# A change to a kernel

A Trainium2 kernel in Tile. Each change is traced through the code before it is run; then its result is given, and at the end why.

## The reference

~~~python
import numpy as np
import jax
import jax.numpy as jnp
def _softmax(x, axis=-1):
    return jax.nn.softmax(x, axis=axis)
def _gelu(x):
    return jax.nn.gelu(x, approximate=True)
def _silu(x):
    return jax.nn.silu(x)
def _sigmoid(x):
    return jax.nn.sigmoid(x)
def _layernorm(x, axis=-1, eps=1e-05):
    m = jnp.mean(x, axis=axis, keepdims=True)
    v = jnp.var(x, axis=axis, keepdims=True)
    return (x - m) / jnp.sqrt(v + eps)
def _scatter_add(tgt, idx, src, axis=0):
    return tgt.at[idx].add(src)
def _segment_sum(src, seg, n):
    return jax.ops.segment_sum(src, seg, n)
kernel_name = 'mk_cond_resid_d1_seqx_r4_d36b50'
def setup_inputs(seed: int=0):
    np.random.seed(seed)
    _w = jnp.asarray
    def _rec_inputs():
        import jax
        import jax.numpy as jnp
        _rk = jax.random.key(seed)
        x = -0.0005207 + 1.001 * jax.random.normal(jax.random.fold_in(_rk, 1), (8, 512, 256), jnp.float32)
        _lenS = 512 - jax.random.randint(jax.random.fold_in(_rk, 7), (8,), 0, max(1, 512 // 4) + 1, jnp.int32)
        _lenS2 = 512 - jax.random.randint(jax.random.fold_in(_rk, 8), (8,), 0, max(1, 512 // 4) + 1, jnp.int32)
        fside_Bx8_0 = jax.random.uniform(jax.random.fold_in(_rk, 11), (8, 8), jnp.float32, 0.0, 0.556406)
        condB_sharedgateprob = jax.random.uniform(jax.random.fold_in(_rk, 12), (8,), jnp.float32, 0.0, 0.794948)
        return (x, fside_Bx8_0, condB_sharedgateprob)
    x, fside_Bx8_0, condB_sharedgateprob = _rec_inputs()
    def _L0_cond_setup():
        import jax, jax.numpy as jnp
        import numpy as np
        E, B, S, D, F = (8, 2, 256, 256, 1024)
        key = jax.random.key(seed)
        ks = jax.random.split(key, 9)
        sc_d = 1.0 / np.sqrt(D)
        sc_f = 1.0 / np.sqrt(F)
        hidden_states = jax.random.normal(ks[0], (B, S, D), dtype=jnp.float32)
        gating_probs = jax.nn.softmax(jax.random.normal(ks[1], (B, E), dtype=jnp.float32), axis=-1)
        shared_gate_prob = jax.nn.sigmoid(jax.random.normal(ks[2], (B, 1), dtype=jnp.float32))
        Wg = jax.random.normal(ks[3], (E, D, F), dtype=jnp.float32) * sc_d
        Wu = jax.random.normal(ks[4], (E, D, F), dtype=jnp.float32) * sc_d
        Wd = jax.random.normal(ks[5], (E, F, D), dtype=jnp.float32) * sc_f
        Sg = jax.random.normal(ks[6], (D, F), dtype=jnp.float32) * sc_d
        Su = jax.random.normal(ks[7], (D, F), dtype=jnp.float32) * sc_d
        Sd = jax.random.normal(ks[8], (F, D), dtype=jnp.float32) * sc_f
        return {'hidden_states': hidden_states, 'gating_probs': gating_probs, 'shared_gate_prob': shared_gate_prob, 'Wg': Wg, 'Wu': Wu, 'Wd': Wd, 'Sg': Sg, 'Su': Su, 'Sd': Sd}
    _L0_cond_all = _L0_cond_setup()
    _L0_cond_in = {k: v for k, v in _L0_cond_all.items() if k in ('Wg', 'Wu', 'Wd', 'Sg', 'Su', 'Sd')}
    del _L0_cond_all
    return {'x': x, 'fside_Bx8_0': fside_Bx8_0, 'condB_sharedgateprob': condB_sharedgateprob, 'L0_cond_Wg': _L0_cond_in['Wg'], 'L0_cond_Wu': _L0_cond_in['Wu'], 'L0_cond_Wd': _L0_cond_in['Wd'], 'L0_cond_Sg': _L0_cond_in['Sg'], 'L0_cond_Su': _L0_cond_in['Su'], 'L0_cond_Sd': _L0_cond_in['Sd']}
def reference(x, fside_Bx8_0, condB_sharedgateprob, L0_cond_Wg, L0_cond_Wu, L0_cond_Wd, L0_cond_Sg, L0_cond_Su, L0_cond_Sd):
    import jax
    import jax.numpy as jnp
    def _L0_cond_ref(hidden_states, gating_probs, shared_gate_prob, Wg, Wu, Wd, Sg, Su, Sd):
        import jax, jax.numpy as jnp
        import numpy as np
        E, B, S, D, F = (8, 2, 256, 256, 1024)
        h = hidden_states
        g = jnp.einsum('bsd,edf->ebsf', h, Wg)
        u = jnp.einsum('bsd,edf->ebsf', h, Wu)
        expert_outs = jnp.einsum('ebsf,efd->ebsd', jax.nn.silu(g) * u, Wd)
        expert_output = jnp.einsum('be,ebsd->bsd', gating_probs, expert_outs)
        shared = jnp.einsum('bsf,fd->bsd', jax.nn.silu(h @ Sg) * (h @ Su), Sd)
        sg = shared_gate_prob[:, :, None]
        return (1.0 - sg) * expert_output + sg * shared
    x = x + _L0_cond_ref(x, fside_Bx8_0, condB_sharedgateprob[:, None], L0_cond_Wg, L0_cond_Wu, L0_cond_Wd, L0_cond_Sg, L0_cond_Su, L0_cond_Sd)
    return x
~~~

## The kernel

This version passes the check below.

~~~python
from contextlib import ExitStack
import concourse.bass as bass
import concourse.tile as tile
from concourse import mybir
from concourse.bass import ts
from concourse.masks import make_identity
from concourse._compat import with_exitstack
F32 = mybir.dt.float32
AF = mybir.ActivationFunctionType
ALU = mybir.AluOpType
PSUM = bass.MemoryType.PSUM
@with_exitstack
def kernel_body(
    ctx: ExitStack,
    tc: tile.TileContext,
    x: bass.AP,
    gates: bass.AP,
    shared_gate: bass.AP,
    Wg: bass.AP,
    Wu: bass.AP,
    Wd: bass.AP,
    Sg: bass.AP,
    Su: bass.AP,
    Sd: bass.AP,
    out: bass.AP,
):
    nc = tc.nc
    B, S, D = x.shape
    E, _, F = Wg.shape
    P = 128
    NT = S // P
    NE = E + 1
    NI = 4
    GRP = F // (NI * P)
    NH = B // NI
    CI = (0.0, 1.0, -1.0, 2.0)
    PAIRS = ((1, 0), (0, 2), (3, 0), (1, 2), (3, 1), (3, 2))
    OWN = (0, 1, 2, 3, 4, 5)
    const = ctx.enter_context(tc.tile_pool(name="const", bufs=1))
    wpool = ctx.enter_context(tc.tile_pool(name="w", bufs=5))
    atpool = ctx.enter_context(tc.tile_pool(name="at", bufs=3))
    upool = ctx.enter_context(tc.tile_pool(name="u", bufs=3))
    xpool = ctx.enter_context(tc.tile_pool(name="xp", bufs=4))
    vpool = ctx.enter_context(tc.tile_pool(name="v", bufs=3))
    bpool = ctx.enter_context(tc.tile_pool(name="b", bufs=2))
    ppool = ctx.enter_context(tc.tile_pool(name="p", bufs=6))
    ddpool = ctx.enter_context(tc.tile_pool(name="dd", bufs=8))
    hpool = ctx.enter_context(tc.tile_pool(name="h", bufs=11))
    sumpool = ctx.enter_context(tc.tile_pool(name="sum", bufs=8))
    tpool = ctx.enter_context(tc.tile_pool(name="t", bufs=2))
    apool = ctx.enter_context(tc.tile_pool(name="ap", bufs=1))
    zpool = ctx.enter_context(tc.tile_pool(name="z", bufs=6))
    spool = ctx.enter_context(tc.tile_pool(name="s", bufs=4))
    dpool = ctx.enter_context(tc.tile_pool(name="d", bufs=2))
    iopool = ctx.enter_context(tc.tile_pool(name="io", bufs=2))
    dram = ctx.enter_context(
        tc.tile_pool(name="dram", bufs=1, space=bass.MemoryType.DRAM)
    )
    ps_g = ctx.enter_context(tc.tile_pool(name="ps_g", bufs=3, space=PSUM))
    ps_o = ctx.enter_context(tc.tile_pool(name="ps_o", bufs=1, space=PSUM))
    ident = const.tile([P, P], F32, name="ident")
    make_identity(nc, ident)
    gp = nc.gpsimd
    ve = nc.vector
    def weights(e):
        return (Wg[e], Wu[e], Wd[e]) if e < E else (Sg, Su, Sd)
    coef = const.tile([P, NE, B], F32, name="coef")
    gt = const.tile([P, B, E], F32, name="gt")
    sgt = const.tile([P, B], F32, name="sgt")
    def load_gates():
        nc.scalar.dma_start(
            gt.rearrange("p b e -> p (b e)"),
            gates.rearrange("b e -> (b e)").partition_broadcast(P),
        )
        nc.scalar.dma_start(sgt, shared_gate.partition_broadcast(P))
    def make_coef():
        rest = const.tile([P, B], F32, name="rest")
        gp.tensor_scalar(rest, sgt, -1.0, 1.0, ALU.mult, ALU.add)
        for e in range(E):
            gp.tensor_tensor(coef[:, e, :], gt[:, :, e], rest, ALU.mult)
        gp.tensor_copy(coef[:, E, :], sgt)
    scratch = {}
    back = {}
    made = []
    xhub = {}
    turned = [False, False]
    po_next = [0]
    held = [False, False]
    def new_po(name, turns=False):
        k = po_next[0]
        if held[k]:
            k = 1 - k
        if not turns:
            po_next[0] = 1 - k
        return ps_o.tile([P, S], F32, tag=f"po{k}", name=name), k
    def turn(bank, blocks):
        for t, block in enumerate(blocks):
            nc.tensor.transpose(bank[:, ts(t, P)], block, ident)
    def load_rows(pool, tag, b):
        rows = []
        for c in range(2):
            t = pool.tile([P, 2, D], F32, tag=tag, name=f"xin{b}_{c}")
            nc.sync.dma_start(
                t, x[b].rearrange("(p t) d -> p t d", t=NT)[:, 2 * c : 2 * c + 2, :]
            )
            rows.append(t)
        return rows
    def turn_x(h, pool, tag, loaded=None):
        rows = loaded or [load_rows(pool, tag, NI * h)]
        for i in range(NI):
            xt = xpool.tile([P, 2, S], F32, tag="x", name=f"x{h}_{i}")
            for n_, k in enumerate((0, 1) if CI[i] == 0.0 else (1, 0)):
                pt, n = new_po(f"ptx{h}_{i}_{k}", h > 0)
                turn(pt, [rows[i][t // 2][:, t % 2, ts(k, P)] for t in range(NT)])
                turned[n] = True
                if k == 1:
                    nc.scalar.copy(xt[:, 1], pt)
                elif CI[i] == 0.0:
                    ve.tensor_copy(xt[:, 0], pt)
                else:
                    ve.scalar_tensor_tensor(
                        xt[:, 0], xt[:, 1], -CI[i], pt, ALU.mult, ALU.add
                    )
                if n_ == 1:
                    xhub[h, i] = xt
                    if len(rows) < NI:
                        rows.append(load_rows(pool, tag, NI * h + i + 1))
                yield
    def make_forms(h, p):
        i, j = PAIRS[p]
        d = CI[i] - CI[j]
        v, b0, b1 = (
            zpool.tile([P, S], F32, tag="z", name=f"f{k}{h}_{p}") for k in range(3)
        )
        ve.tensor_sub(v, xhub[h, i][:, 0], xhub[h, j][:, 0])
        if d != 1.0:
            ve.tensor_scalar(v, v, 1.0 / d, None, ALU.mult)
        ve.tensor_add(b0, v, xhub[h, j][:, 1])
        gp.tensor_tensor(b1, v, xhub[h, i][:, 1], ALU.add)
        made.append((h, p, (v, b0, b1)))
    def store_made():
        for h, p, tiles in made:
            scratch[h, p] = dram.tile([P, 3, S], F32, tag=f"xs{h}_{p}", name=f"xs{h}_{p}")
            for k, t in enumerate(tiles):
                nc.sync.dma_start(scratch[h, p][:, k], t)
        made.clear()
    def x_difference(u, p):
        i, j = PAIRS[p]
        v = vpool.tile([P, S], F32, tag="v", name=f"v{u.name}_{p}")
        if (u.h, p) not in scratch:
            d = CI[i] - CI[j]
            ve.tensor_sub(v, xhub[u.h, i][:, 0], xhub[u.h, j][:, 0])
            if d != 1.0:
                ve.tensor_scalar(v, v, 1.0 / d, None, ALU.mult)
        else:
            nc.sync.dma_start(v, scratch[u.h, p][:, 0])
        u.V[p] = v
    def x_sums(u, p):
        i, j = PAIRS[p]
        v = u.V[p]
        b = bpool.tile([P, 2, S], F32, tag="b", name=f"b{u.name}_{p}")
        if (u.h, p) not in scratch:
            ve.tensor_add(b[:, 0], v, xhub[u.h, j][:, 1])
            gp.tensor_tensor(b[:, 1], v, xhub[u.h, i][:, 1], ALU.add)
            scratch[u.h, p] = dram.tile(
                [P, 3, S], F32, tag=f"xs{u.h}_{p}", name=f"xs{u.h}_{p}"
            )
            u.store.append((scratch[u.h, p], v, b))
        else:
            nc.sync.dma_start(b, scratch[u.h, p][:, 1:3])
        u.VB[p] = b
    def store_forms(u):
        for to, v, b in u.store:
            nc.sync.dma_start(to[:, 0], v)
            nc.sync.dma_start(to[:, 1:3], b)
        u.store = []
    def touch_banks():
        banks = [
            pool.tile([P, S], F32, tag=tag, name=f"touch{tag}{k}")
            for pool, tag, n in ((ps_g, "g0", 3), (ps_g, "g1", 3), (ps_o, "po0", 1), (ps_o, "po1", 1))
            for k in range(n)
        ]
        zero = zpool.tile([P, 2 * S], mybir.dt.bfloat16, tag="z", name="zero")[:, :S]
        ve.memset(zero, 0.0)
        warm = const.tile([P, 1], F32, name="warm")
        nc.scalar.activation(warm, ident[:, 0:1], AF.Silu)
        for bank in banks:
            nc.tensor.matmul(bank, zero[:, 0:P], zero, start=True, stop=True)
    class Unit:
        pass
    units = []
    for h in range(NH):
        for e in range(NE):
            for g in range(GRP):
                u = Unit()
                u.n, u.h, u.e, u.g = len(units), h, e, g
                u.opens = e == 0 and g == 0
                u.closes = e == NE - 1 and g == GRP - 1
                u.name = f"{h}_{e}_{g}"
                u.raw, u.at, u.U, u.W, u.V, u.VB = {}, {}, {}, {}, {}, {}
                u.Ps, u.Ds, u.f, u.bank, u.h_ = {}, {}, {}, {}, {}
                u.sg, u.rows, u.cols, u.X, u.store = {}, {}, {}, {}, []
                u.sums = []
                u.ad, u.Ud, u.Wd = {}, {}, {}
                units.append(u)
    def load_w(u, i):
        t = wpool.tile([P, 2, 2, P], F32, tag="w", name=f"w{u.name}_{i}")
        for m in range(2):
            nc.sync.dma_start(
                t[:, m],
                weights(u.e)[m][:, ts(NI * u.g + i, P)].rearrange(
                    "(k p) f -> p k f", p=P
                ),
            )
        u.raw[i] = t
    def make_at(u, i):
        raw = u.raw[i]
        if CI[i] == 0.0:
            u.at[i] = raw[:, :, 1]
            return
        t = atpool.tile([P, 2, P], F32, tag="at", name=f"at{u.name}_{i}")
        at_of(t, CI[i], raw[:, :, 0], raw[:, :, 1])
        u.at[i] = t
    def at_of(t, c, a, A):
        if c == -1.0:
            gp.tensor_tensor(t, A, a, ALU.subtract)
        else:
            gp.tensor_tensor(t, a, A, ALU.add)
            if c == 2.0:
                gp.tensor_tensor(t, t, a, ALU.add)
    def w_difference(u, p):
        i, j = PAIRS[p]
        U = upool.tile([P, 2, P], F32, tag="u", name=f"u{u.name}_{p}")
        gp.tensor_tensor(U, u.at[i], u.at[j], ALU.subtract)
        u.U[p] = U
    def w_sums(u, p):
        i, j = PAIRS[p]
        d = CI[i] - CI[j]
        W = bpool.tile([P, 2, 2, P], F32, tag="wb", name=f"wb{u.name}_{p}")
        a = [u.raw[k][:, :, 0] for k in (i, j)]
        if d != 1.0:
            for r in range(2):
                nc.scalar.mul(W[:, r], a[r], d)
                a[r] = W[:, r]
        gp.tensor_tensor(W[:, 0], u.U[p], a[0], ALU.subtract)
        gp.tensor_tensor(W[:, 1], a[1], u.U[p], ALU.subtract)
        u.W[p] = W
    def load_d(u):
        t = dpool.tile([P, NI, D], F32, tag="wd", name=f"wd{u.name}")
        r0 = NI * u.g * P
        nc.sync.dma_start(
            t, weights(u.e)[2][r0 : r0 + NI * P].rearrange("(c p) d -> p c d", p=P)
        )
        u.raw_d = t
    def make_ad(u):
        a, A = u.raw_d[:, :, 0:P], u.raw_d[:, :, P : 2 * P]
        t = dpool.tile([P, NI - 1, P], F32, tag="ad", name=f"ad{u.name}")
        for i in range(NI):
            u.ad[i] = A[:, i]
            if CI[i] != 0.0:
                u.ad[i] = t[:, i - 1]
                at_of(u.ad[i], CI[i], a[:, i], A[:, i])
        u.a2 = dpool.tile([P, NI, P], F32, tag="a2", name=f"a2{u.name}", bufs=1)
        nc.scalar.mul(u.a2, a, 2.0)
    def d_forms(u, p):
        i, j = PAIRS[p]
        lo, hi = min(i, j), max(i, j)
        U = upool.tile([P, P], F32, tag="ud", name=f"ud{u.name}_{p}", bufs=6)
        gp.tensor_tensor(U, u.ad[i], u.ad[j], ALU.subtract)
        W = upool.tile([P, 2, P], F32, tag="wd", name=f"wd{u.name}_{p}", bufs=6)
        at, d = U.unsqueeze(1).to_broadcast([P, 2, P]), CI[i] - CI[j]
        for c, a in ((2.0, u.a2), (1.0, u.raw_d)):
            if d >= c:
                gp.tensor_tensor(W, at, a[:, lo : hi + 1 : hi - lo, 0:P], ALU.subtract)
                at, d = W, d - c
        u.Ud[p] = U
        u.Wd[p] = {lo: W[:, 0], hi: W[:, 1]}
    def new_bank(u, m, name):
        return ps_g.tile([P, S], F32, tag=f"g{m}", name=f"{name}{m}_{u.name}")
    def finish(u, m, i, j, bank):
        if m == 0:
            s = spool.tile([P, S], F32, tag="sg", name=f"sg{i}{j}_{u.name}")
            nc.scalar.activation(s, bank, AF.Silu)
            u.sg[i, j] = s
        else:
            b = NI * u.h + j
            t = hpool.tile([P, S], F32, tag="h", name=f"h{i}{j}_{u.name}")
            ve.scalar_tensor_tensor(
                t, u.sg[i, j], coef[:, u.e, b : b + 1], bank, ALU.mult, ALU.mult
            )
            u.h_[i, j] = t
    def P_step(u, i, m):
        bank = new_bank(u, m, f"c{i}{i}")
        u.bank[i, i, m] = bank
        nc.tensor.matmul(
            bank, u.raw[i][:, m, 0], xhub[u.h, i][:, 0], start=True, stop=True
        )
        if i < 3:
            t = ppool.tile([P, S], F32, tag="p", name=f"P{i}{m}_{u.name}")
            nc.scalar.copy(t, bank)
            u.Ps[i, m] = t
        for p, (k, j) in enumerate(PAIRS):
            if max(k, j) == i:
                o = u.Ps[min(k, j), m]
                t = o
                if i < 3:
                    t = zpool.tile([P, S], F32, tag="z", name=f"f{k}{j}{m}_{u.name}")
                if k == i:
                    ve.tensor_sub(t, o, bank)
                else:
                    ve.tensor_sub(t, bank, o)
                u.f[p, m] = t
    def Q_step(u, i, m):
        bank = u.bank[i, i, m]
        nc.tensor.matmul(
            bank, u.at[i][:, m], xhub[u.h, i][:, 1],
            start=False, stop=True, skip_group_check=True,
        )
        finish(u, m, i, i, bank)
        t = ddpool.tile([P, S], F32, tag="dd", name=f"D{i}{m}_{u.name}")
        nc.scalar.copy(t, bank)
        u.Ds[i, m] = t
    def seed(u, p):
        i, j = PAIRS[p]
        for m in range(2):
            u.bank[j, i, m] = new_bank(u, m, f"c{j}{i}")
            nc.scalar.copy(u.bank[j, i, m], u.f[p, m])
    def R1_step(u, p, m):
        i, j = PAIRS[p]
        bank = u.bank[j, i, m]
        nc.tensor.matmul(
            bank, u.U[p][:, m], u.V[p], start=False, stop=True, skip_group_check=True
        )
        other = new_bank(u, m, f"c{i}{j}")
        u.bank[i, j, m] = other
        ve.tensor_sub(other, u.Ds[j, m], bank)
    def R_step(u, p, m, r):
        i, j = PAIRS[p] if r == 0 else PAIRS[p][::-1]
        bank = u.bank[i, j, m]
        nc.tensor.matmul(
            bank, u.W[p][:, r, m], u.VB[p][:, r],
            start=False, stop=True, skip_group_check=True,
        )
        if r == 1:
            ve.tensor_add(bank, bank, u.Ds[j, m])
        finish(u, m, i, j, bank)
    def h_sums(u, p):
        i, j = PAIRS[p]
        u.X[p] = tpool.tile([P, S], F32, tag="t", name=f"X{p}_{u.name}")
        ve.tensor_sub(u.X[p], u.h_[j, i], u.h_[i, j])
        for k, l in ((i, j), (j, i)):
            for which, n in (("rows", k), ("cols", l)):
                u.sums.append((which, n, (k, l)))
    def add_sum(u):
        which, n, at = u.sums.pop(0)
        sums = getattr(u, which)
        first = n not in sums
        if first:
            sums[n] = sumpool.tile([P, S], F32, tag="sum", name=f"{which}{n}_{u.name}")
        gp.tensor_tensor(sums[n], u.h_[n, n] if first else sums[n], u.h_[at], ALU.add)
    def flush_sums(u, which, n):
        while any(w == which and k == n for w, k, _ in u.sums):
            add_sum(u)
    combos = []
    def down(u, acc):
        def tile_of(key):
            acc[key] = apool.tile(
                [P, S], F32, tag=f"acc{key[0]}{key[1]}", name=f"acc{key[0]}{key[1]}_{u.h}"
            )
            return acc[key]
        def put(key, bank, s):
            if key not in acc:
                if s == 1.0:
                    nc.scalar.copy(tile_of(key), bank)
                else:
                    nc.scalar.mul(tile_of(key), bank, s)
            elif s == 1.0:
                ve.tensor_add(acc[key], bank, acc[key])
            elif s == -1.0:
                ve.tensor_sub(acc[key], acc[key], bank)
            else:
                ve.scalar_tensor_tensor(acc[key], bank, s, acc[key], ALU.mult, ALU.add)
        def carried(key, w, b):
            po, k = new_po(f"{key[0]}{key[1]}_{u.name}")
            seeded = key in acc and not turned[k]
            turned[k] = False
            if seeded:
                nc.scalar.copy(po, acc[key])
            nc.tensor.matmul(
                po, w, b, start=not seeded, stop=True, skip_group_check=seeded
            )
            if seeded:
                nc.scalar.copy(acc[key], po)
            else:
                put(key, po, 1.0)
        def single(key, w, b):
            po, k = new_po(f"{key[0]}{key[1]}_{u.name}")
            turned[k] = False
            nc.tensor.matmul(po, w, b, start=True, stop=True)
            return po, k
        def pair(p):
            i, j = PAIRS[p]
            d = CI[i] - CI[j]
            A, k = single(("r", p), u.Wd[p][i], u.h_[i, j])
            put(("B", j), A, 1.0)
            held[k] = True
            yield
            if p in OWN:
                carried(("S", p), u.Wd[p][j], u.h_[j, i])
            else:
                o, _ = single(("s", p), u.Wd[p][j], u.h_[j, i])
                put(("B", i), o, -1.0)
                put(("V", p), o, -1.0)
            yield
            nc.tensor.matmul(
                A, u.Ud[p], u.X[p], start=False, stop=True, skip_group_check=True
            )
            put(("V", p), A, 1.0)
            held[k] = False
            po_next[0] = 1 - k
            if u.closes:
                V, b = acc["V", p], (acc["b", i], acc["b", j])
                if p in OWN:
                    combos.append((V, -1.0, acc["S", p]))
                    combos.append((acc["B", i], -1.0, acc["S", p]))
                combos.append((b[0], 1.0 / d, V))
                combos.append((b[1], -1.0 / d, V))
            yield
        def ends_of(i):
            if CI[i] != 0.0:
                combos.append((acc["B", i], -CI[i], acc["b", i]))
            combos.append((u.h, i, acc))
        for p in range(5):
            yield from pair(p)
        for what in ("p0", "q0", 5, "q1", "p1", "q2", "p2", "q3", "p3"):
            if what == 5:
                yield from pair(5)
                continue
            i = int(what[1])
            if what[0] == "p":
                flush_sums(u, "rows", i)
                carried(("b", i), u.raw_d[:, i, 0:P], u.rows[i])
            else:
                flush_sums(u, "cols", i)
                po, _ = single(("q", i), u.ad[i], u.cols[i])
                put(("B", i), po, 1.0)
            if u.closes and what in ("q0", "p1", "p2", "p3"):
                ends_of(i)
            yield
    def combine():
        to, s, what = combos.pop(0)
        if not isinstance(s, float):
            h, i, acc = to, s, what
            for r in (0, 1):
                ends[h, i, r] = acc["bB"[r], i]
        elif s in (1.0, -1.0):
            ve.tensor_tensor(to, to, what, ALU.add if s > 0 else ALU.subtract)
        else:
            ve.scalar_tensor_tensor(to, what, s, to, ALU.mult, ALU.add)
    BACK = [(0, 1), (0, 0), (1, 1), (2, 1), (1, 0), (2, 0), (3, 1), (3, 0)]
    def block_of(a, b, r):
        return a[b].rearrange("(p t) d -> p t d", t=NT)[:, :, ts(r, P)]
    def load_back(h, i, r, pool=None, tag="io"):
        if (h, i, r) not in back:
            xr = (pool or iopool).tile([P, NT, P], F32, tag=tag, name=f"xr{h}_{i}_{r}")
            nc.sync.dma_start(xr, block_of(x, NI * h + i, r))
            back[h, i, r] = xr
        return back[h, i, r]
    def turn_back(h, i, r):
        b = NI * h + i
        block = ends.pop((h, i, r))
        xr = load_back(h, i, r)
        if h + 1 < NH:
            pt, n = new_po(f"pto{b}_{r}", True)
            turned[n] = True
        else:
            pt = ps_g.tile([P, S], F32, tag=f"g{r}", name=f"pto{b}_{r}")
        turn(pt, [block[:, ts(t, P)] for t in range(NT)])
        ve.tensor_add(xr, pt.rearrange("p (t d) -> p t d", t=NT), xr)
        nc.sync.dma_start(block_of(out, b, r), xr)
        n = BACK.index((i, r)) + 1
        if h + 1 < NH and n < len(BACK):
            load_back(h, *BACK[n])
    HUB_STEPS = [
        (what[0], int(what[1]), int(what[2]))
        for what in "Q00 Q01 P10 P11 P20 P21 Q10 Q11 Q20 Q21 P30 P31 R00 Q30 R01 Q31".split()
    ]
    def gate_up(u, nxt):
        def differences(p):
            x_difference(u, p)
            w_difference(u, p)
        def sums(p):
            x_sums(u, p)
            w_sums(u, p)
        for p, make in ((0, w_difference), (0, w_sums), (1, w_difference), (1, w_sums)):
            make(u, p)
        if u.n:
            make_at(u, 3)
        w_difference(u, 2)
        ahead = ((0, x_difference), (0, x_sums), (1, x_difference), (1, x_sums), (2, x_difference))
        if u.n:
            for p, make in ahead:
                make(u, p)
        step = 0
        for kind, i, m in HUB_STEPS:
            if kind == "P" and i == 3 and m == 0:
                seed(u, 0)
            if kind == "Q":
                Q_step(u, i, m)
            elif kind == "P":
                P_step(u, i, m)
                if u.n == 0 and m == 1 and i in (1, 3):
                    for p, make in ahead[:2] if i == 1 else ahead[2:]:
                        make(u, p)
            else:
                R1_step(u, 0, m)
            step += 1
            if step == 2 and u.n:
                make_ad(u)
            if step in (3, 5, 7, 9, 11, 13) and u.n:
                d_forms(u, (step - 3) // 2)
            yield
        if u.n == 0:
            make_ad(u)
            for p in range(len(PAIRS)):
                d_forms(u, p)
        for p in range(len(PAIRS)):
            last = p + 1 == len(PAIRS)
            if p + 3 < len(PAIRS):
                differences(p + 3)
            if nxt is not None:
                if p >= 2:
                    load_w(nxt, p - 2)
                    if p < 5:
                        make_at(nxt, p - 2)
            store_forms(u)
            if p == 5:
                store_made()
                if nxt is not None:
                    load_d(nxt)
            if not last:
                seed(u, p + 1)
            for m in range(2):
                if not last:
                    R1_step(u, p + 1, m)
                elif nxt is not None:
                    P_step(nxt, 0, m)
                yield
                for r in range(2):
                    R_step(u, p, m, r)
                    if m == 1 and r == 1:
                        h_sums(u, p)
                        if p + 2 < len(PAIRS):
                            sums(p + 2)
                    yield
    HUB = "GGD" * 8
    BLOCK = "GGDGGDGGD"
    ORDER = HUB + BLOCK * 6
    FIRST = "TGGTGGTGG" + "G" * 16 + BLOCK * 5
    TAKE = 22
    ends = {}
    since_close = 1000
    BACK_AT = (4, 7, 10, 13, 15, 18, 21, 24)
    HAND = {mybir.EngineType.PE, mybir.EngineType.Pool}
    by_hand = ExitStack()
    by_hand.enter_context(
        tc.manual_schedule(engines=HAND | {mybir.EngineType.Activation})
    )
    load_gates()
    touch_banks()
    loaded = []
    for i in range(NI):
        loaded.append(load_rows(hpool, "h", i))
        load_w(units[0], i)
    turning = turn_x(0, hpool, "h", loaded)
    for _ in range(2):
        next(turning)
    for m in range(2):
        P_step(units[0], 0, m)
    load_d(units[0])
    make_coef()
    for i in range(NI):
        make_at(units[0], i)
    behind, acc = iter(()), {}
    for u in units:
        final = u.closes
        if u.opens and u.h:
            since_close = 0
        nxt = units[u.n + 1] if u.n + 1 < len(units) else None
        g = gate_up(u, nxt)
        nG = 0
        for what in ORDER if u.n else FIRST:
            if what == "G":
                if nG == TAKE:
                    for _ in behind:
                        pass
                    if u.opens:
                        acc = {}
                    behind = down(u, acc)
                if final and nxt is not None:
                    if nG == 18:
                        turning = turn_x(u.h + 1, iopool, "io")
                    if nG >= 18 and nG % 3 == 0:
                        next(turning, None)
                    if nG in (33, 39, 45):
                        make_forms(u.h + 1, (nG - 33) // 6)
                    if nG in (39, 45, 51):
                        store_made()
                if nG > TAKE and nG % 2 == 0 and len(u.sums) > 0:
                    add_sum(u)
                if nG < TAKE and u.n and units[u.n - 1].sums:
                    add_sum(units[u.n - 1])
                next(g)
                nG += 1
            elif what == "T":
                for _ in range(2):
                    next(turning, None)
            else:
                next(behind, None)
                since_close += 1
                for _ in range(2 if nxt is not None else len(combos)):
                    if combos:
                        combine()
                if since_close in BACK_AT:
                    turn_back(u.h - 1, *BACK[BACK_AT.index(since_close)])
        for _ in g:
            pass
        if u.n == 0:
            by_hand.close()
            by_hand.enter_context(tc.manual_schedule(engines=HAND))
        for _ in turning:
            pass
    for n, at in enumerate(BACK):
        load_back(NH - 1, *at, *((zpool, "z") if n < 6 else (iopool, "io")))
    for _ in behind:
        while combos:
            combine()
    for i, r in ((0, 0), (0, 1), (1, 0), (1, 1), (2, 0), (2, 1), (3, 0), (3, 1)):
        turn_back(NH - 1, i, r)
    by_hand.close()
_INS = [
    "x",
    "fside_Bx8_0",
    "condB_sharedgateprob",
    "L0_cond_Wg",
    "L0_cond_Wu",
    "L0_cond_Wd",
    "L0_cond_Sg",
    "L0_cond_Su",
    "L0_cond_Sd",
]
_OUTS = [((8, 512, 256), "float32")]
def kernel(**inputs):
    import numpy as _np
    import concourse.bacc as _bacc
    import concourse.tile as _tile
    from concourse import mybir as _mybir
    from concourse.bass_utils import run_bass_kernel_spmd as _run
    nc = _bacc.Bacc("TRN2", target_bir_lowering=False, num_devices=1)
    arrays, args = {}, []
    for name in _INS:
        a = _np.ascontiguousarray(inputs[name])
        arrays[f"in_{name}_dram"] = a
        args.append(nc.dram_tensor(f"in_{name}_dram", a.shape, _mybir.dt.from_np(a.dtype), kind="ExternalInput").ap())
    for i, (shape, dtype) in enumerate(_OUTS):
        dt = _mybir.dt.from_np(_np.dtype(dtype))
        args.append(nc.dram_tensor(f"out_{i}_dram", shape, dt, kind="ExternalOutput").ap())
    with _tile.TileContext(nc) as tc:
        kernel_body(tc, *args)
    r = _run(nc, [arrays], core_ids=[0])
    got = tuple(r.results[0][f"out_{i}_dram"] for i in range(len(_OUTS)))
    return got[0]
~~~

## The check

Each version is built for the chip and then run in the instruction-level simulator with its race detector on. The run must end, and the outputs must be finite and agree with the reference within bounds. A version can fail by a data race, a semaphore race, a deadlock, NaN or inf, wrong values, a read of memory that it has not written, or a refusal by the build. The simulator fills memory that was never written with NaN and refuses most reads of bytes that still belong to an earlier tile. Tile gives a tile its slot at its first write; tiles of one tag take their slots in the order in which the code first writes them, while other ready work may be reordered; a deadlock over slots is found when the kernel is built.

## Change 1, to the kernel above

~~~diff
--- before.py
+++ after.py
@@ -35,7 +35,7 @@
     NH = B // NI
     CI = (0.0, 1.0, -1.0, 2.0)
     PAIRS = ((1, 0), (0, 2), (3, 0), (1, 2), (3, 1), (3, 2))
-    OWN = (0, 1, 2, 3, 4, 5)
+    OWN = (0, 1, 2, 3)
     const = ctx.enter_context(tc.tile_pool(name="const", bufs=1))
     wpool = ctx.enter_context(tc.tile_pool(name="w", bufs=5))
     atpool = ctx.enter_context(tc.tile_pool(name="at", bufs=3))
@@ -52,7 +52,7 @@
     zpool = ctx.enter_context(tc.tile_pool(name="z", bufs=6))
     spool = ctx.enter_context(tc.tile_pool(name="s", bufs=4))
     dpool = ctx.enter_context(tc.tile_pool(name="d", bufs=2))
-    iopool = ctx.enter_context(tc.tile_pool(name="io", bufs=2))
+    iopool = ctx.enter_context(tc.tile_pool(name="io", bufs=4))
     dram = ctx.enter_context(
         tc.tile_pool(name="dram", bufs=1, space=bass.MemoryType.DRAM)
     )
@@ -81,8 +81,8 @@
         gp.tensor_copy(coef[:, E, :], sgt)
     scratch = {}
     back = {}
-    made = []
     xhub = {}
+    xdram = {}
     turned = [False, False]
     po_next = [0]
     held = [False, False]
@@ -105,12 +105,11 @@
             )
             rows.append(t)
         return rows
-    def turn_x(h, pool, tag, loaded=None):
-        rows = loaded or [load_rows(pool, tag, NI * h)]
+    def turn_x(h, rows):
         for i in range(NI):
             xt = xpool.tile([P, 2, S], F32, tag="x", name=f"x{h}_{i}")
             for n_, k in enumerate((0, 1) if CI[i] == 0.0 else (1, 0)):
-                pt, n = new_po(f"ptx{h}_{i}_{k}", h > 0)
+                pt, n = new_po(f"ptx{h}_{i}_{k}")
                 turn(pt, [rows[i][t // 2][:, t % 2, ts(k, P)] for t in range(NT)])
                 turned[n] = True
                 if k == 1:
@@ -123,27 +122,57 @@
                     )
                 if n_ == 1:
                     xhub[h, i] = xt
-                    if len(rows) < NI:
-                        rows.append(load_rows(pool, tag, NI * h + i + 1))
                 yield
-    def make_forms(h, p):
-        i, j = PAIRS[p]
-        d = CI[i] - CI[j]
-        v, b0, b1 = (
-            zpool.tile([P, S], F32, tag="z", name=f"f{k}{h}_{p}") for k in range(3)
-        )
-        ve.tensor_sub(v, xhub[h, i][:, 0], xhub[h, j][:, 0])
-        if d != 1.0:
-            ve.tensor_scalar(v, v, 1.0 / d, None, ALU.mult)
-        ve.tensor_add(b0, v, xhub[h, j][:, 1])
-        gp.tensor_tensor(b1, v, xhub[h, i][:, 1], ALU.add)
-        made.append((h, p, (v, b0, b1)))
-    def store_made():
-        for h, p, tiles in made:
-            scratch[h, p] = dram.tile([P, 3, S], F32, tag=f"xs{h}_{p}", name=f"xs{h}_{p}")
-            for k, t in enumerate(tiles):
-                nc.sync.dma_start(scratch[h, p][:, k], t)
-        made.clear()
+    def prepare(h):
+        def tile_of(name):
+            return iopool.tile([P, S], F32, tag="io", name=f"{name}{h}")
+        for i in range(NI):
+            to = xdram[h, i] = dram.tile([P, 2, S], F32, tag=f"xd{h}_{i}", name=f"xd{h}_{i}")
+            rows = load_rows(iopool, "io", NI * h + i)
+            yield
+            yield
+            both = {}
+            for k in (1, 0):
+                pt, n = new_po(f"ptx{h}_{i}_{k}", True)
+                turned[n] = True
+                turn(pt, [rows[t // 2][:, t % 2, ts(k, P)] for t in range(NT)])
+                both[k] = tile_of(f"xt{i}_{k}_")
+                if k == 1 or CI[i] == 0.0:
+                    nc.scalar.copy(both[k], pt)
+                else:
+                    ve.scalar_tensor_tensor(both[0], both[1], -CI[i], pt, ALU.mult, ALU.add)
+                yield
+            yield
+            for k in (1, 0):
+                nc.sync.dma_start(to[:, k], both[k])
+            yield
+        for p, (i, j) in enumerate(PAIRS):
+            d = CI[i] - CI[j]
+            to = dram.tile([P, 3, S], F32, tag=f"xs{h}_{p}", name=f"xs{h}_{p}")
+            at = []
+            for n, k in ((i, 0), (j, 0), (j, 1), (i, 1)):
+                t = tile_of(f"f{p}_{n}_{k}_")
+                nc.sync.dma_start(t, xdram[h, n][:, k])
+                at.append(t)
+            yield
+            yield
+            v = at[0]
+            ve.tensor_sub(v, v, at[1])
+            if d != 1.0:
+                ve.tensor_scalar(v, v, 1.0 / d, None, ALU.mult)
+            yield
+            ve.tensor_add(at[2], v, at[2])
+            gp.tensor_tensor(at[3], v, at[3], ALU.add)
+            yield
+            yield
+            yield
+            for k, n in ((0, 0), (1, 2), (2, 3)):
+                nc.sync.dma_start(to[:, k], at[n])
+            scratch[h, p] = to
+            yield
+    def load_x(h, i):
+        xhub[h, i] = xpool.tile([P, 2, S], F32, tag="x", name=f"x{h}_{i}")
+        nc.sync.dma_start(xhub[h, i], xdram[h, i])
     def x_difference(u, p):
         i, j = PAIRS[p]
         v = vpool.tile([P, S], F32, tag="v", name=f"v{u.name}_{p}")
@@ -346,6 +375,8 @@
         finish(u, m, i, j, bank)
     def h_sums(u, p):
         i, j = PAIRS[p]
+        if not starred(u, p):
+            return
         u.X[p] = tpool.tile([P, S], F32, tag="t", name=f"X{p}_{u.name}")
         ve.tensor_sub(u.X[p], u.h_[j, i], u.h_[i, j])
         for k, l in ((i, j), (j, i)):
@@ -361,7 +392,10 @@
     def flush_sums(u, which, n):
         while any(w == which and k == n for w, k, _ in u.sums):
             add_sum(u)
-    combos = []
+    def starred(u, p):
+        return u.n + 1 < len(units) or p < 4
+    def closes(u, p):
+        return u.closes and starred(u, p) or u.n + 2 == len(units) and p >= 4
     def down(u, acc):
         def tile_of(key):
             acc[key] = apool.tile(
@@ -380,19 +414,23 @@
                 ve.tensor_sub(acc[key], acc[key], bank)
             else:
                 ve.scalar_tensor_tensor(acc[key], bank, s, acc[key], ALU.mult, ALU.add)
-        def carried(key, w, b):
+        def seeded(key, w, b):
             po, k = new_po(f"{key[0]}{key[1]}_{u.name}")
-            seeded = key in acc and not turned[k]
+            full = key in acc and not turned[k]
             turned[k] = False
-            if seeded:
+            if full:
                 nc.scalar.copy(po, acc[key])
             nc.tensor.matmul(
-                po, w, b, start=not seeded, stop=True, skip_group_check=seeded
-            )
-            if seeded:
+                po, w, b, start=not full, stop=True, skip_group_check=full
+            )
+            return po, full
+        def carried(key, w, b):
+            po, full = seeded(key, w, b)
+            if full:
                 nc.scalar.copy(acc[key], po)
             else:
                 put(key, po, 1.0)
+            return po if full else acc[key]
         def single(key, w, b):
             po, k = new_po(f"{key[0]}{key[1]}_{u.name}")
             turned[k] = False
@@ -405,58 +443,55 @@
             put(("B", j), A, 1.0)
             held[k] = True
             yield
-            if p in OWN:
-                carried(("S", p), u.Wd[p][j], u.h_[j, i])
+            args = u.Wd[p][j], u.h_[j, i]
+            if p in OWN and not closes(u, p):
+                carried(("S", p), *args)
             else:
-                o, _ = single(("s", p), u.Wd[p][j], u.h_[j, i])
+                if p in OWN:
+                    o, full = seeded(("S", p), *args)
+                    if not full:
+                        ve.tensor_add(o, o, acc["S", p])
+                else:
+                    o, _ = single(("s", p), *args)
                 put(("B", i), o, -1.0)
                 put(("V", p), o, -1.0)
             yield
             nc.tensor.matmul(
                 A, u.Ud[p], u.X[p], start=False, stop=True, skip_group_check=True
             )
-            put(("V", p), A, 1.0)
+            if closes(u, p):
+                ve.tensor_add(A, A, acc["V", p])
+                put(("b", i), A, 1.0 / d)
+                put(("b", j), A, -1.0 / d)
+            else:
+                put(("V", p), A, 1.0)
             held[k] = False
             po_next[0] = 1 - k
-            if u.closes:
-                V, b = acc["V", p], (acc["b", i], acc["b", j])
-                if p in OWN:
-                    combos.append((V, -1.0, acc["S", p]))
-                    combos.append((acc["B", i], -1.0, acc["S", p]))
-                combos.append((b[0], 1.0 / d, V))
-                combos.append((b[1], -1.0 / d, V))
-            yield
-        def ends_of(i):
-            if CI[i] != 0.0:
-                combos.append((acc["B", i], -CI[i], acc["b", i]))
-            combos.append((u.h, i, acc))
-        for p in range(5):
-            yield from pair(p)
-        for what in ("p0", "q0", 5, "q1", "p1", "q2", "p2", "q3", "p3"):
-            if what == 5:
-                yield from pair(5)
+            yield
+        if u.n + 1 < len(units):
+            order = (0, 1, 2, 3, 4, "p0", "q0", 5, "q1", "p1", "q2", "p2", "q3", "p3")
+        else:
+            order = (0, 1, 2, "q0", "p0", 3, "q3", "p3", "q1", "p1", "q2", "p2")
+        done = {}
+        for what in order:
+            if isinstance(what, int):
+                yield from pair(what)
                 continue
             i = int(what[1])
             if what[0] == "p":
                 flush_sums(u, "rows", i)
-                carried(("b", i), u.raw_d[:, i, 0:P], u.rows[i])
+                done[what] = carried(("b", i), u.raw_d[:, i, 0:P], u.rows[i])
             else:
                 flush_sums(u, "cols", i)
                 po, _ = single(("q", i), u.ad[i], u.cols[i])
                 put(("B", i), po, 1.0)
-            if u.closes and what in ("q0", "p1", "p2", "p3"):
-                ends_of(i)
-            yield
-    def combine():
-        to, s, what = combos.pop(0)
-        if not isinstance(s, float):
-            h, i, acc = to, s, what
-            for r in (0, 1):
-                ends[h, i, r] = acc["bB"[r], i]
-        elif s in (1.0, -1.0):
-            ve.tensor_tensor(to, to, what, ALU.add if s > 0 else ALU.subtract)
-        else:
-            ve.scalar_tensor_tensor(to, what, s, to, ALU.mult, ALU.add)
+                done[what] = po
+            if u.closes and f"p{i}" in done and f"q{i}" in done:
+                if CI[i] != 0.0:
+                    put(("B", i), done[f"p{i}"], -CI[i])
+                for r in (0, 1):
+                    ends[u.h, i, r] = acc["bB"[r], i]
+            yield
     BACK = [(0, 1), (0, 0), (1, 1), (2, 1), (1, 0), (2, 0), (3, 1), (3, 0)]
     def block_of(a, b, r):
         return a[b].rearrange("(p t) d -> p t d", t=NT)[:, :, ts(r, P)]
@@ -469,18 +504,43 @@
     def turn_back(h, i, r):
         b = NI * h + i
         block = ends.pop((h, i, r))
+        pt, n = new_po(f"pto{b}_{r}", True)
+        turned[n] = True
+        turn(pt, [block[:, ts(t, P)] for t in range(NT)])
+        pt = pt.rearrange("p (t d) -> p t d", t=NT)
+        if h + 1 == NH:
+            for c, xr in enumerate(last_rows[i]):
+                part = xr[:, :, ts(r, P)]
+                ve.tensor_add(part, pt[:, 2 * c : 2 * c + 2], part)
+            return
         xr = load_back(h, i, r)
-        if h + 1 < NH:
-            pt, n = new_po(f"pto{b}_{r}", True)
-            turned[n] = True
-        else:
-            pt = ps_g.tile([P, S], F32, tag=f"g{r}", name=f"pto{b}_{r}")
-        turn(pt, [block[:, ts(t, P)] for t in range(NT)])
-        ve.tensor_add(xr, pt.rearrange("p (t d) -> p t d", t=NT), xr)
+        ve.tensor_add(xr, pt, xr)
         nc.sync.dma_start(block_of(out, b, r), xr)
         n = BACK.index((i, r)) + 1
-        if h + 1 < NH and n < len(BACK):
+        if n < len(BACK):
             load_back(h, *BACK[n])
+    last_rows = {}
+    tails = {}
+    def tail_banks(j, pools):
+        tails[j] = [
+            pool.tile([P, 2, D], F32, tag=tag, name=f"tail{j}_{c}")
+            for c, (pool, tag) in enumerate(pools)
+        ]
+    def tail(u, i, j, first):
+        for t in range(NT):
+            bank = tails[j][t // 2][:, t % 2]
+            nc.tensor.matmul(
+                bank, u.h_[i, j][:, ts(t, P)], u.raw_d[:, i],
+                start=first, stop=True, skip_group_check=True,
+            )
+    def store_rows(j):
+        b = NI * (NH - 1) + j
+        for c, xr in enumerate(last_rows[j]):
+            if j in tails:
+                ve.tensor_add(xr, tails[j][c], xr)
+            nc.sync.dma_start(
+                out[b].rearrange("(p t) d -> p t d", t=NT)[:, 2 * c : 2 * c + 2, :], xr
+            )
     HUB_STEPS = [
         (what[0], int(what[1]), int(what[2]))
         for what in "Q00 Q01 P10 P11 P20 P21 Q10 Q11 Q20 Q21 P30 P31 R00 Q30 R01 Q31".split()
@@ -534,10 +594,8 @@
                     if p < 5:
                         make_at(nxt, p - 2)
             store_forms(u)
-            if p == 5:
-                store_made()
-                if nxt is not None:
-                    load_d(nxt)
+            if p == 5 and nxt is not None:
+                load_d(nxt)
             if not last:
                 seed(u, p + 1)
             for m in range(2):
@@ -557,6 +615,18 @@
     BLOCK = "GGDGGDGGD"
     ORDER = HUB + BLOCK * 6
     FIRST = "TGGTGGTGG" + "G" * 16 + BLOCK * 5
+    LAST = (
+        HUB + BLOCK * 4 + "GDGDGDGDGGD" + "GDGDBGDBGDGDGDS"
+        + "BBXBBXBBXXSSS"
+    )
+    ENDS = [(0, 0), (0, 1), (3, 0), (3, 1), (1, 0), (1, 1), (2, 0), (2, 1)]
+    TAILS = [
+        (1, 3, ((ps_g, "g0"), (ps_g, "g1"))),
+        (3, 1, ((ps_g, "g0"), (ps_g, "g0"))),
+        (3, 2, ((ps_o, "po0"), (ps_o, "po1"))),
+        (2, 3, None),
+    ]
+    STORES = [0, 1, 2, 3]
     TAKE = 22
     ends = {}
     since_close = 1000
@@ -572,7 +642,7 @@
     for i in range(NI):
         loaded.append(load_rows(hpool, "h", i))
         load_w(units[0], i)
-    turning = turn_x(0, hpool, "h", loaded)
+    turning = turn_x(0, loaded)
     for _ in range(2):
         next(turning)
     for m in range(2):
@@ -581,7 +651,7 @@
     make_coef()
     for i in range(NI):
         make_at(units[0], i)
-    behind, acc = iter(()), {}
+    behind, acc, ahead = iter(()), {}, prepare(1)
     for u in units:
         final = u.closes
         if u.opens and u.h:
@@ -589,7 +659,7 @@
         nxt = units[u.n + 1] if u.n + 1 < len(units) else None
         g = gate_up(u, nxt)
         nG = 0
-        for what in ORDER if u.n else FIRST:
+        for what in FIRST if u.n == 0 else LAST if nxt is None else ORDER:
             if what == "G":
                 if nG == TAKE:
                     for _ in behind:
@@ -597,15 +667,13 @@
                     if u.opens:
                         acc = {}
                     behind = down(u, acc)
-                if final and nxt is not None:
-                    if nG == 18:
-                        turning = turn_x(u.h + 1, iopool, "io")
-                    if nG >= 18 and nG % 3 == 0:
-                        next(turning, None)
-                    if nG in (33, 39, 45):
-                        make_forms(u.h + 1, (nG - 33) // 6)
-                    if nG in (39, 45, 51):
-                        store_made()
+                if final and nxt is not None and nG in (18, 21, 24, 27):
+                    load_x(u.h + 1, (nG - 18) // 3)
+                if nxt is None and nG == 40:
+                    for i in range(NI):
+                        last_rows[i] = load_rows(
+                            *((zpool, "z") if i < 3 else (iopool, "io")), NI * u.h + i
+                        )
                 if nG > TAKE and nG % 2 == 0 and len(u.sums) > 0:
                     add_sum(u)
                 if nG < TAKE and u.n and units[u.n - 1].sums:
@@ -615,28 +683,32 @@
             elif what == "T":
                 for _ in range(2):
                     next(turning, None)
+            elif what == "B":
+                turn_back(u.h, *ENDS.pop(0))
+            elif what == "X":
+                i, j, pools = TAILS.pop(0)
+                if pools:
+                    tail_banks(j, pools)
+                tail(u, i, j, bool(pools))
+            elif what == "S":
+                store_rows(STORES.pop(0))
             else:
                 next(behind, None)
                 since_close += 1
-                for _ in range(2 if nxt is not None else len(combos)):
-                    if combos:
-                        combine()
-                if since_close in BACK_AT:
+                if ahead is not None and u.n >= 2 and since_close % 2 == 0:
+                    next(ahead, None)
+                if u.opens and since_close in BACK_AT:
                     turn_back(u.h - 1, *BACK[BACK_AT.index(since_close)])
         for _ in g:
             pass
+        if u.closes:
+            for _ in ahead:
+                pass
         if u.n == 0:
             by_hand.close()
             by_hand.enter_context(tc.manual_schedule(engines=HAND))
         for _ in turning:
             pass
-    for n, at in enumerate(BACK):
-        load_back(NH - 1, *at, *((zpool, "z") if n < 6 else (iopool, "io")))
-    for _ in behind:
-        while combos:
-            combine()
-    for i, r in ((0, 0), (0, 1), (1, 0), (1, 1), (2, 0), (2, 1), (3, 0), (3, 1)):
-        turn_back(NH - 1, i, r)
     by_hand.close()
 _INS = [
     "x",
~~~

### Trace

Step 1. The hunks in order.
- `OWN` shrinks to four pairs, so tags `accS4` and `accS5` go. `io` goes from 2 to 4 slots.
- `turn_x` takes rows. `make_forms` and `store_made` are replaced by `prepare` (io tiles, DRAM `xd*` and `xs*`, po banks) and `load_x`.
- `h_sums` skips pairs 4 and 5 in the last unit. `closes` and `starred` are new.
- `down`: `seeded`/`carried` are split and the combos are folded into `put`. The last unit gets its own order.
- `turn_back` uses po banks only. `last_rows` (z, io), `tail_banks`, `tail` and `store_rows` use g0, g1, po0 and po1.
- The driver gains `LAST`, `ENDS`, `TAILS`, `STORES`, and `prepare(1)` is stepped on D.

Step 2. Space in bytes. const about 1216, w 10240, at 3072, u 12288, xp 16384, v 6144, b 12288, p 12288, dd 16384, h 22528, sum 16384, t 4096, acc 18 x 2048 = 36864, z 12288, s 8192, d 13312, io 8192. The sum is 212160, against about 208 KiB. Two acc tiles left and two io slots came, so the total equals the earlier one. PSUM stays at 6 + 2 banks; a tail tile `[P, 2, D]` F32 is 2048 bytes, one bank.

Step 3. `prepare`. Per i it holds two row tiles and two `both` tiles, four io slots; per pair it holds four `f` tiles. Does a later tile wait on something behind it? The last uses of the four come in code before the next writes, so slots return. Steps needed: 4 x 6 + 6 x 7 = 66. Units 2 to 17 give 16 x 26 / 2 = 208, so it ends before unit 17. `scratch[h, p] = to` precedes unit 18's reads, and the loads read tracked DRAM tiles.

Step 4. `load_x` at nG 18, 21, 24, 27 of unit 17. The x slots of h = 0 are last read by `Q_step` 3, at the sixteenth G (nG 15), and `x_sums` there reads scratch. `P_step(nxt, 0, m)` comes at p = 5, after all four loads. Closed by the order of `HUB_STEPS`.

Step 5. Algebra of closing. Before: V -= S, B_i -= S, b_i += V/d, b_j -= V/d, B_i -= c_i b_i. Now `o` holds the full S (seeded, or `ve.tensor_add(o, o, acc["S", p])`), and it is subtracted from B_i and V. Then `A` gains acc V and goes to b with ±1/d. Same sums. `put(("B", j), A, 1.0)` comes before `A` is changed. Each vector instruction has at most one PSUM input. For pairs 4 and 5 of h = 1, `closes` holds in unit 34, the last where they are starred.

Step 6. Is b final when p_i is carried? Last order: 0, 1, 2, q0, p0, 3, q3, p3, q1, p1, q2, p2. Pairs touching 0 are 0, 1, 2; touching 3 is 2; touching 1 and 2 include 3. All precede. For h = 0, pair 5 = (3, 2) precedes p2 and p3. `done["p.."]` is read in the same trip with CI nonzero, before its bank is reused.

Step 7. Transposes in po set `turned[n]`, so the next matmul of `down` there has `start=True` over all 512 columns. A held bank is avoided by `if held[k]: k = 1 - k`. This closes the seeding question for po.

Step 8. Unit 18: the old down has 11 steps left (p0, q0, three of pair 5, six p/q), and 11 Ds come before TAKE. Back transposes fall at D 4, 7, 10, 13, 15, 18, 21, 24. The new acc B2 is first written at D 15, after (2,1) at 13; B1 at D 24, after (1,1) at 10; B3 at D 25, after 21. b1 to b3 come later than 24. No slot cycle.

Step 9. `LAST`: G count 16 + 24 + 6 + 6 = 52. Ds after TAKE are 9 + 5 + 6 = 20, against 4 x 3 + 8 = 20 steps. First B follows D 16, with end 0 ready since D 11. There are eight Bs, four Xs and four Ss. `last_rows` at nG 40 takes six z slots; the z tiles `f` of pairs 0, 1, 3 were consumed by `seed(u, 3)` at nG 28. io serves batch 3 after `prepare` and all back loads.

Step 10. Coverage of tails: missing products in the last unit are h[3,1], h[1,3], h[3,2], h[2,3], and `TAILS` has exactly these. `u.h_[i, j][:, ts(t, P)]` as stationary gives token rows p*NT + t, which matches `last_rows`. g0 takes three tiles, g1 one, and po comes after the last B. Slots hold.

Step 11. Written bits in `tail`. `TAILS[0]` = (1, 3, g0/g1), first = True. t = 0: `bank = tails[3][0][:, 0]`, columns 0-255, `start=True`. t = 1: `tails[3][0][:, 1]`, columns 256-511 of the same bank, again `start=True`. What does the second start do to the first half? The Trainium skill's PSUM page states that a first matmul clears the bits of the whole 2 KiB bank over the quadrants written, not the data, and sets bits only on its own columns. All 128 partitions are written. After t = 1, columns 0-255 hold the right data with bits clear. The same happens for t = 2, 3 in the g1 bank.

Step 12. Does anything read those bits? `TAILS[3]` = (2, 3, None) gives `first` = False, so `start=False` onto the same tiles. At t = 0 and t = 2 the bits are clear, so the matmul overwrites: the product of h[1,3] is lost. At t = 1 and t = 3 the bits are set and it adds. Nothing writes those banks between; the (3,1) tail takes other g0 slots. `skip_group_check=True` silences the group check. Tails 1 and 2 get one matmul per region, so data survives there.

Step 13. Size: for batch 7, tokens with t = 0 or 2, all 256 columns lack one 128-wide chunk of the shared expert. A chunk entry is roughly 0.1 times the gate, beside outputs near 1. That is far over fp32 rounding and touches one sixteenth of the output. The overwritten words hold the finite h[2,3] product, so no NaN.

Step 14. Weighing. Space, slots, closing sums and DRAM ordering hold by the printed lines. The certain fault is the second `start=True` in a shared bank followed by an accumulating pass over tile `tails[3]`, on every schedule. It would raise no error and should show up in the comparison. The remaining doubt is a gate small enough, or bounds loose enough, to hide it. The forecast is wrong values.

Verdict before the run: it gives wrong values (chance of passing: 10 in 100).

### Result

The version gave wrong values.

~~~text
output 0 (8, 512, 256): relative error 2.110e-02 (under 2e-2 is asked for); farthest at (7, 52, 126): 2.090256452560425 for 2.638594388961792
~~~

## Trying a fix

Steps 11 and 12 found this fault. The 2.110e-02 error peaks at (7, 52, 126): batch 7 is `j` = 3, and token 52 is p = 13, t = 0. A repair must keep both halves of every `tail_banks` tile accumulating; zeroing them before `start=False` does so.

~~~diff
--- before.py
+++ after.py
@@ -527,10 +527,12 @@
             for c, (pool, tag) in enumerate(pools)
         ]
-    def tail(u, i, j, first):
+        for bank in tails[j]:
+            ve.memset(bank, 0.0)
+    def tail(u, i, j):
         for t in range(NT):
             bank = tails[j][t // 2][:, t % 2]
             nc.tensor.matmul(
                 bank, u.h_[i, j][:, ts(t, P)], u.raw_d[:, i],
-                start=first, stop=True, skip_group_check=True,
+                start=False, stop=True, skip_group_check=True,
             )
     def store_rows(j):
@@ -690,5 +692,5 @@
                 if pools:
                     tail_banks(j, pools)
-                tail(u, i, j, bool(pools))
+                tail(u, i, j)
             elif what == "S":
                 store_rows(STORES.pop(0))
~~~

Each tail bank starts at zero, so its first matmul gives the same value whether it adds or overwrites, and it leaves its bits set. No later start clears them, so h[2,3] adds to h[1,3]. Six Vector writes are new, but no tile or byte of space is. They become the first writes of the tail slots, whose earlier users all precede them in code. A small second numerical fault could remain; that doubt is modest. Chance of passing: 91 in 100.

The patched version passed the check.

The run confirms that the products kept in `tails[3]` now add up; no chip ran the patched version. The patch cures the fault, at the price of six Vector writes ahead of the tail matmuls. "Every `tail_banks` tile" is too wide: only `tails[3]` gets a second pass, so with `start=True` left on `tails[1]` and `tails[2]` their memsets were not needed for the values.

## Why change 1 failed

The deciding rule, that a start clears written bits over the whole bank and leaves the data, is the Trainium skill's, on its PSUM page. Before the change, each accumulating matmul covered a whole bank and no other start came in between. Zero is a safe seed on trn2 whether the bits are set or clear. By the same page a chip would silently lose the product too (not run).

The trace in hindsight. The forecast was right. Step 12 decided it, resting on the bits worked out in step 11. One number is false. Step 13 says "roughly 0.1 times the gate"; with silu(g)*u of about 0.6 rms, weights of 1/32 and 128 terms, the figure is about 0.21. Step 2's addition to 212160 bytes (with const taken as about 1216), 66 against 208 steps, 52 Gs, 20 Ds, 11 steps left over, and one sixteenth of the output hold. The result settles step 14's doubt about a gate or bounds that hide the loss: it shows, though only by 0.0011 over the bound. The patched version passes, so no second fault large enough to fail the check was hidden.

To carry over. When matmul outputs share one PSUM bank on the same 32-partition quadrants and a later pass accumulates onto them, check that no other start there comes between a region's first matmul and the pass that adds to it (for these tail banks, either only the first matmul sets start, or the bank is zeroed and none does); a second start leaves the earlier region's data but clears its bits, so the next accumulation replaces it.
